# Attention output bias added to the stored x1 rows in DRAM by accumulating DMAs, replacing the per-load bias adds on Pool and DVE

A Trainium2 kernel in raw Bass, reviewed for correctness before it was run.

## The reference

~~~python
import numpy as np
import jax
import jax.numpy as jnp
def _softmax(x, axis=-1):
    return jax.nn.softmax(x, axis=axis)
def _gelu(x):
    return jax.nn.gelu(x, approximate=True)
def _silu(x):
    return jax.nn.silu(x)
def _sigmoid(x):
    return jax.nn.sigmoid(x)
def _layernorm(x, axis=-1, eps=1e-05):
    m = jnp.mean(x, axis=axis, keepdims=True)
    v = jnp.var(x, axis=axis, keepdims=True)
    return (x - m) / jnp.sqrt(v + eps)
def _scatter_add(tgt, idx, src, axis=0):
    return tgt.at[idx].add(src)
def _segment_sum(src, seg, n):
    return jax.ops.segment_sum(src, seg, n)
kernel_name = 'mk_xattn_ffn_d1_seqx_r2_a729a8'
def setup_inputs(seed: int=0):
    np.random.seed(seed)
    _w = jnp.asarray
    def _rec_inputs():
        import jax
        import jax.numpy as jnp
        _rk = jax.random.key(seed)
        x = 7.22e-05 + 1 * jax.random.normal(jax.random.fold_in(_rk, 1), (8, 1024, 512), jnp.float32)
        _lenS = 1024 - jax.random.randint(jax.random.fold_in(_rk, 7), (8,), 0, max(1, 1024 // 4) + 1, jnp.int32)
        _lenS2 = 64 - jax.random.randint(jax.random.fold_in(_rk, 8), (8,), 0, max(1, 64 // 4) + 1, jnp.int32)
        _ctx_768P = jax.random.normal(jax.random.fold_in(_rk, 11), (8, 16, 384), jnp.float32)
        _ctx_768c = jax.random.dirichlet(jax.random.fold_in(_rk, 511), 0.3 * jnp.ones((16,), jnp.float32), (8, 64))
        _ctx_768t = jnp.einsum('bsk,bkd->bsd', _ctx_768c, _ctx_768P)
        _ctx_768t = _ctx_768t * jax.lax.rsqrt(jnp.mean(jnp.square(_ctx_768t)) + 1e-12) * 0.953939
        ctx_768 = -0.000191848 + 0.999787 * (_ctx_768t + 0.3 * jax.random.normal(jax.random.fold_in(_rk, 611), (8, 64, 384), jnp.float32))
        return (x, ctx_768)
    x, ctx_768 = _rec_inputs()
    def _L0_xattn_setup():
        import jax, jax.numpy as jnp
        import numpy as np
        NUM_HEADS = 16
        CLAMP = 10000.0
        key = jax.random.key(seed)
        ks = jax.random.split(key, 8)
        B, Nq, Nkv, Cq, Ckv = (4, 1024, 1024, 512, 384)
        s_q = 1.0 / np.sqrt(Cq)
        s_kv = 1.0 / np.sqrt(Ckv)
        return {'query': jax.random.normal(ks[0], (B, Nq, Cq), jnp.float32), 'key_value': jax.random.normal(ks[1], (B, Nkv, Ckv), jnp.float32), 'Wq': jax.random.normal(ks[2], (Cq, Cq), jnp.float32) * s_q, 'bq': jnp.zeros((Cq,), jnp.float32), 'Wk': jax.random.normal(ks[3], (Ckv, Cq), jnp.float32) * s_kv, 'bk': jnp.zeros((Cq,), jnp.float32), 'Wv': jax.random.normal(ks[4], (Ckv, Cq), jnp.float32) * s_kv, 'bv': jnp.zeros((Cq,), jnp.float32), 'Wo': jax.random.normal(ks[5], (Cq, Cq), jnp.float32) * s_q, 'bo': jnp.zeros((Cq,), jnp.float32)}
    _L0_xattn_all = _L0_xattn_setup()
    _L0_xattn_in = {k: v for k, v in _L0_xattn_all.items() if k in ('Wq', 'bq', 'Wk', 'bk', 'Wv', 'bv', 'Wo', 'bo')}
    del _L0_xattn_all
    def _L0_ffn_setup():
        import jax, jax.numpy as jnp
        import numpy as np
        B, S, D_MODEL, D_FF = (4, 1024, 512, 2048)
        def _quantum_transform(hidden, theta, w_real, w_imag):
            imag = w_imag * jnp.sin(theta + hidden * 0.1)
            quantum_phase = jnp.cos(theta) * w_real + jnp.sin(theta) * w_imag
            return hidden + quantum_phase * imag * 0.1
        key = jax.random.key(seed)
        ks = jax.random.split(key, 8)
        return {'x': jax.random.normal(ks[0], (B, S, D_MODEL), dtype=jnp.float32), 'W1': jax.random.normal(ks[1], (D_MODEL, D_FF), dtype=jnp.float32) * (1.0 / np.sqrt(D_MODEL)), 'b1': jnp.zeros((D_FF,), dtype=jnp.float32), 'quantum_phases': jax.random.normal(ks[2], (D_FF,), dtype=jnp.float32) * (2.0 * np.pi), 'quantum_weights_real': jax.random.normal(ks[3], (D_FF,), dtype=jnp.float32) * 0.1, 'quantum_weights_imag': jax.random.normal(ks[4], (D_FF,), dtype=jnp.float32) * 0.1, 'W2': jax.random.normal(ks[5], (D_FF, D_MODEL), dtype=jnp.float32) * (1.0 / np.sqrt(D_FF)), 'b2': jnp.zeros((D_MODEL,), dtype=jnp.float32)}
    _L0_ffn_all = _L0_ffn_setup()
    _L0_ffn_in = {k: v for k, v in _L0_ffn_all.items() if k in ('W1', 'b1', 'quantum_phases', 'quantum_weights_real', 'quantum_weights_imag', 'W2', 'b2')}
    del _L0_ffn_all
    return {'x': x, 'ctx_768': ctx_768, 'L0_xattn_Wq': _L0_xattn_in['Wq'], 'L0_xattn_bq': _L0_xattn_in['bq'], 'L0_xattn_Wk': _L0_xattn_in['Wk'], 'L0_xattn_bk': _L0_xattn_in['bk'], 'L0_xattn_Wv': _L0_xattn_in['Wv'], 'L0_xattn_bv': _L0_xattn_in['bv'], 'L0_xattn_Wo': _L0_xattn_in['Wo'], 'L0_xattn_bo': _L0_xattn_in['bo'], 'L0_ffn_W1': _L0_ffn_in['W1'], 'L0_ffn_b1': _L0_ffn_in['b1'], 'L0_ffn_quantum_phases': _L0_ffn_in['quantum_phases'], 'L0_ffn_quantum_weights_real': _L0_ffn_in['quantum_weights_real'], 'L0_ffn_quantum_weights_imag': _L0_ffn_in['quantum_weights_imag'], 'L0_ffn_W2': _L0_ffn_in['W2'], 'L0_ffn_b2': _L0_ffn_in['b2']}
def reference(x, ctx_768, L0_xattn_Wq, L0_xattn_bq, L0_xattn_Wk, L0_xattn_bk, L0_xattn_Wv, L0_xattn_bv, L0_xattn_Wo, L0_xattn_bo, L0_ffn_W1, L0_ffn_b1, L0_ffn_quantum_phases, L0_ffn_quantum_weights_real, L0_ffn_quantum_weights_imag, L0_ffn_W2, L0_ffn_b2):
    import jax
    import jax.numpy as jnp
    def _L0_xattn_ref(query, key_value, Wq, bq, Wk, bk, Wv, bv, Wo, bo):
        import jax, jax.numpy as jnp
        import numpy as np
        NUM_HEADS = 16
        CLAMP = 10000.0
        B, Nq, Cq = query.shape
        Nkv = key_value.shape[1]
        H = NUM_HEADS
        D = Cq // H
        scale = D ** (-0.5)
        q = (query @ Wq + bq).reshape(B, Nq, H, D).transpose(0, 2, 1, 3)
        k = (key_value @ Wk + bk).reshape(B, Nkv, H, D).transpose(0, 2, 1, 3)
        v = (key_value @ Wv + bv).reshape(B, Nkv, H, D).transpose(0, 2, 1, 3)
        attn = jnp.einsum('bhqd,bhkd->bhqk', q, k) * scale
        attn = jnp.clip(attn, -CLAMP, CLAMP)
        attn = jax.nn.softmax(attn, axis=-1)
        attn = jnp.where(jnp.any(jnp.isnan(attn)), jnp.asarray(1.0 / Nkv, attn.dtype), attn)
        x = jnp.einsum('bhqk,bhkd->bqhd', attn, v).reshape(B, Nq, Cq)
        return x @ Wo + bo
    def _L0_ffn_ref(x, W1, b1, quantum_phases, quantum_weights_real, quantum_weights_imag, W2, b2):
        import jax, jax.numpy as jnp
        import numpy as np
        B, S, D_MODEL, D_FF = (4, 1024, 512, 2048)
        def _quantum_transform(hidden, theta, w_real, w_imag):
            imag = w_imag * jnp.sin(theta + hidden * 0.1)
            quantum_phase = jnp.cos(theta) * w_real + jnp.sin(theta) * w_imag
            return hidden + quantum_phase * imag * 0.1
        hidden = jnp.einsum('bsd,df->bsf', x, W1) + b1
        q = _quantum_transform(hidden, quantum_phases, quantum_weights_real, quantum_weights_imag)
        act = jax.nn.relu(q)
        return jnp.einsum('bsf,fd->bsd', act, W2) + b2
    x = x + _L0_xattn_ref(_layernorm(x, axis=-1), ctx_768, L0_xattn_Wq, L0_xattn_bq, L0_xattn_Wk, L0_xattn_bk, L0_xattn_Wv, L0_xattn_bv, L0_xattn_Wo, L0_xattn_bo)
    x = x + _L0_ffn_ref(_layernorm(x, axis=-1), L0_ffn_W1, L0_ffn_b1, L0_ffn_quantum_phases, L0_ffn_quantum_weights_real, L0_ffn_quantum_weights_imag, L0_ffn_W2, L0_ffn_b2)
    return x
_drawn_inputs = setup_inputs
def setup_inputs(seed=0):
    import zlib
    import numpy as np
    out = dict(_drawn_inputs(seed))
    spreads = {'L0_xattn_bq': (0.0, 0.385),
     'L0_xattn_bk': (0.0, 2.0),
     'L0_xattn_bv': (0.0, 0.1),
     'L0_xattn_bo': (0.0, 0.1),
     'L0_ffn_b1': (0.0, 0.1),
     'L0_ffn_b2': (0.0, 0.1)}
    factors = {'L0_ffn_quantum_phases': 8.0,
     'L0_ffn_quantum_weights_real': 42.361,
     'L0_ffn_quantum_weights_imag': 8.0}
    for name, (base, spread) in spreads.items():
        noise = np.random.default_rng([zlib.crc32(name.encode()), seed]).standard_normal(out[name].shape)
        drawn = base * np.exp(spread * noise) if base else spread * noise
        out[name] = jnp.asarray(drawn.astype(out[name].dtype))
    for name, factor in factors.items():
        out[name] = (out[name] * factor).astype(out[name].dtype)
    return out
~~~

## The kernel before

This version passed the check below.

Parts that the change does not touch are left out, as marked.

~~~python
from contextlib import ExitStack
import math
import numpy as np
import concourse.bass as bass
from concourse import mybir
F32 = mybir.dt.float32
F32R = mybir.dt.float32r
I32 = mybir.dt.int32
ALU = mybir.AluOpType
ACT = mybir.ActivationFunctionType
AX_X = mybir.AxisListType.X
P = 128
BANKS, BANK = 8, 512
B, N, C = 8, 1024, 512
HEADS, KEYS, CK = 16, 64, 384
FF = 2048
D = C // HEADS
SCALE = float(D) ** -0.5
CLAMP = 10000.0
EPS = 1e-5
TOK = 512
TILES = B * N // TOK
TPB = N // TOK
NB = TOK // P
KC = C // P
KK = CK // P
HG = P // D
GROUPS = TILES * KC
GB = TPB * KC
SG = HG * KEYS
PAIRS = HG // 2
FC = FF // P
HALF1 = FC // 2
FP = FC // 2
FFN_PAIRS = TILES // 2
PLAIN = 2
STEPS_F = (FFN_PAIRS - 1) * FP
PRODUCTS = ("P1", "P6", "P4", "P2", "P5", "P7", "P3")
NP = len(PRODUCTS)
OPERANDS = ("B11", "B21", "T1", "T2", "T4", "T3", "B22")
MOVING = {"P1": "B11", "P2": "B21", "P3": "B22", "P4": "T4", "P5": "T1", "P6": "T2", "P7": "T3"}
BANK_OF = {"P1": 0, "P2": 0, "P6": 1, "P7": 1, "P5": 2, "P3": 2, "P4": 3}
OPENS = ("P1", "P6", "P5", "P4")
OPERAND_SUMS = ("T1", "T2", "T4", "T3")
# ... lines 45 to 47 left out
ROUND = 1.5 * 2.0 ** 23
TWO_PI = 2.0 * math.pi
SIN_SCALE = 6.283185
PI_DOWN = 3.1415925
PI_A = 6.28125
PI_B = float(np.float32(np.round((TWO_PI - PI_A) * 2.0 ** 20) / 2.0 ** 20))
PI_C = TWO_PI - PI_A - PI_B
LAG_A = 2
LAG_B = 3
SCORE_BUFS = 3
STAGE = 2
LATE_STAGE = STAGE + NB
ACTS = LAG_B + 1
XBUFS = 2
O_BUFS = 7
STEPS_A = GROUPS + LAG_A + NB
SWEPT = FC - 2
XT_AT = (1, 2, 6, 8, 9, 10, 11)
FIRST_XT_AT = (24, 25, 29, 30, 31)
FIRST_SUMS_AT = (28, 29, 30, 31)
T_SUMS_AT = (4, 5, 7, 8)
SUMS_AT, SUMS_EACH = 2, 3
GUARDED = TILES - 2
CONSTS = 5
WARM = 30, 2
PAR_REDUCED = 19
S_BANKS = NB * SG // BANK
TURNED = 2
# ... lines 76 to 89 left out
LAST_Y_BANKS = (5, 4, 7, 6, 5, 4)
XT0_BANKS = (3, 4, 6, 7)
K_BANKS, K_STEPS = (2, 3, 7, 5), (None, None, None, 1)
V_BANKS, V_STEPS = (2, 6, 2, 6), (0, 0, 1, 3)
K_SPLIT_STEPS = (None, None, 0, 1)
V_SPLIT_STEPS, V_LO_STEPS = (0, 1, 2, 5), (1, 2, 4, 6)
WO_STEPS = (3, 4, 5, 5)
WO_BY_POOL = (1, 3)
WARM_BANK = 1
# ... lines 99 to 107 left out
def xattn_ffn(nc, x, ctxt, wq, bq, wk, bk, wv, bv, wo, bo, w1, b1, phases, w_real, w_imag,
# ... lines 109 to 113 left out
    with stack:
        def sem(name):
            return stack.enter_context(nc.semaphore(name))
        def sems(name, n):
            return [sem(f"{name}{i}") for i in range(n)]
        def sbuf(where, name, shape, dt=F32):
            return where.enter_context(nc.sbuf_tensor(name, shape, dt))
# ... lines 121 to 213 left out
        psum = stack.enter_context(nc.psum_tensor("psum", [P, BANKS, BANK], F32))
# ... lines 215 to 232 left out
        par_step = sem("par_step")
        x_in = sems("x_in", XBUFS)
        first_in = sems("first_in", NB)
        res_in, x1_stored = sems("res_in", NB), sems("x1_stored", NB)
        out_stored, last_stored = sems("out_stored", XBUFS), sem("last_stored")
        weights_in = sems("weights_in", W1_SLOTS)
        wq_in, wo_in, w1_in = weights_in[:KC], weights_in[KC:], weights_in
        stage_in = sems("stage_in", STAGE) + kt_stored
        w_hi_done, w_lo_done = sem("w_hi_done"), sem("w_lo_done")
        stats_done, eps_done, rstd_done, xn_done = (sem(n) for n in ("stats_done", "eps_done", "rstd_done", "xn_done"))
        stats_raw, shift_rows_done = sem("stats_raw"), sem("shift_rows_done")
        q_full_done, halves_done = sem("q_full_done"), sem("halves_done")
        x1_whole = sem("x1_whole")
        xt_psum, xt_hi_done, xt_lo_done = sem("xt_psum"), sem("xt_hi_done"), sem("xt_lo_done")
        q_psum, q_hi_done, q_lo_done = sem("q_psum"), sem("q_hi_done"), sem("q_lo_done")
        s_psum, clip_done, square_done = sem("s_psum"), sem("clip_done"), sem("square_done")
        top_done, shift_done, exp_done = sem("top_done"), sem("shift_done"), sem("exp_done")
        total_done, inv_done, prob_done = sem("total_done"), sem("inv_done"), sem("prob_done")
        pt_psum, pt_hi_done, pt_lo_done = sem("pt_psum"), sem("pt_hi_done"), sem("pt_lo_done")
# ... lines 252 to 261 left out
        sin_done, wave_done = sem("sin_done"), sem("wave_done")
        act_hi_done, act_lo_done = sem("act_hi_done"), sem("act_lo_done")
        f_psum, rows_psum, y2_done = sem("f_psum"), sem("rows_psum"), sem("y2_done")
        w2_stored, parts_stored, sums_stored = sems("w2_stored", W2_SLOTS), sems("parts_stored", 2), sems("sums_stored", 2)
        sum_raw_in, sums_done, sum_hi_done, sum_lo_done = sems("sum_raw_in", 2), sem("sums_done"), sem("sum_hi_done"), sem("sum_lo_done")
        t_done, xo_hi_done, xo_lo_done = sem("t_done"), sem("xo_hi_done"), sem("xo_lo_done")
        acc_in, acc_biased, b2_biased = sems("acc_in", 2), sem("acc_biased"), sem("b2_biased")
        rows_added, out_added = sems("rows_added", 2), sems("out_added", 2)
        SPLIT0 = 2 * KC
        ffn_chunks = [("w1", f) for f in range(HALF1)]
        for f in range(FC):
            ffn_chunks += [("w2", f)] + [("w1", HALF1 + f)] * (f < FC - HALF1)
        FFN_CHUNKS = len(ffn_chunks)
        w1_split = {f: SPLIT0 + n + 1 for n, (kind, f) in enumerate(ffn_chunks) if kind == "w1"}
# ... lines 276 to 301 left out
        def pair_summed(j):
            p, rest = divmod(j - SUMS_AT, SUMS_EACH)
            return p if 0 <= p < FP and not rest else None
        def x_loads(T):
            return 16 * ((T + 1) // XBUFS - (T >= TILES and T % XBUFS == 0))
        def stats_blocks(i):
            if i < 2:
                return i + 1, range(NB)
            t, n = divmod(i, KC)
            return t + 2, half_blocks(n) if t and n < 2 and t + 2 < TILES else range(0)
        def scaled_tile(i):
            T = i // KC + 2
            return 1 if i == 1 else T if i % KC == KC - 1 and T < TILES else None
        def half_rows(part):
            return slice(part * NB // 2, (part + 1) * NB // 2)
        def by_pair(row):
            return row.rearrange("p (g c) -> p g c", g=2)
        def half_blocks(part):
            return range(part * NB // 2, (part + 1) * NB // 2)
        SQ = 32
        moved_out = turn_dram.rearrange("h b j a y -> h a j b y")
        moved_in = turn_dram.rearrange("h b j a y -> h (b j) (a y)").rearrange("h p (q x) -> h p q x", q=KC * NB)
        kt_squares = kt[:].bitcast(F32).rearrange("p g s c -> p (g s c)")
        def rows_to_turn(T, half):
            return x_sb[T % XBUFS][:, 2 * half:2 * half + 2, :].rearrange("p n (k b j) -> p k b n j", k=KC, b=NB)
        def kt_turned(half):
            return kt_squares[:, half * 2 * C:(half + 1) * 2 * C].rearrange("p (b k n j) -> p k b n j", b=NB, k=KC, n=2)
# ... lines 329 to 338 left out
        TURNED_TILES = TILES - TURNED
# ... lines 340 to 346 left out
        PLACE = {"B11": raw_operand("B11"), "B21": raw_operand("B21"), "B12": raw_operand("B12"),
# ... lines 348 to 358 left out
        def chain_at(i, kind):
            return PLAIN * FC + 4 * i + kind
        def first_half(T, c):
            return 2 * FC * T + c
        def second_half(T, c):
            return 2 * FC * T + FC + c
        def plain_hid(j):
            return p1_sb[:] if j % 3 == 2 else hid[:, j % 3, :]
        def turned_at(T):
            return TURNED_TILES + T - 1
        def whole_rows(T, half):
            return NB + 2 * (T - 1) + half + 1
        def plain_events():
            order = []
            for j in range(PLAIN * FC):
                t, f = divmod(j, FC)
                order.append(("chunk", j))
                if f >= LAG_B:
# ... lines 377 to 407 left out
        def _(sp):
# ... lines 409 to 414 left out
            def load_x(t):
                if t >= XBUFS:
                    sp.wait_ge(xt_lo_done, KC * (t - XBUFS + 1))
                sp.dma_start(x_sb[t % XBUFS][:], x_rows[t]).then_inc(x_in[t % XBUFS], 16)
            def carry_out(T, half):
                sp.wait_ge(a_turned, 2 * (T - TURNED) + half + 1)
# ... lines 421 to 473 left out
            for blk in range(NB):
                sp.dma_start(x_sb[0][:, blk, :], x_rows[0][:, blk, :]).then_inc(first_in[blk], 16)
            sp.dma_start(ctxt_sb[:], ctxt.rearrange("(k p) n -> p k n", p=P)).then_inc(ctx_in, 16)
            sp.dma_start(wk_sb[:], wk.rearrange("(k p) c -> p k c", p=P)).then_inc(kw_in, 16)
# ... lines 478 to 497 left out
            for n in range(STAGE):
                load_chunk(n)
            sp.dma_start(bo_row[:], bo.partition_broadcast(P)).then_inc(bo_in, 16)
            load_x(3)
            store_values(2)
# ... lines 503 to 509 left out
            for n in range(TILES * NB):
# ... lines 511 to 529 left out
                sp.wait_ge(y_done, n + 1)
                sp.dma_start(x1_rows[t][:, blk, :], res[:, blk, :]).then_inc(x1_stored[blk], 16)
                if 0 < n < TILES * NB - NB + 1:
                    t1, blk1 = divmod(n + NB - 1, NB)
                    sp.wait_ge(x1_stored[blk1], 16 * t1)
                    sp.dma_start(res[:, blk1, :], x_rows[t1][:, blk1, :]).then_inc(res_in[blk1], 16)
                if blk == NB - 1 and t < HALF1:
                    load_chunk(STAGE + t)
                if blk == NB - 1 and HALF1 <= t < HALF1 + 2 * len(W1_PARTS):
                    store_part(0, t - HALF1)
                if n == NB * GUARDED + 1:
                    sp.wait_ge(guard_done, 1)
                    sp.wait_ge(xt_lo_done, KC * TILES)
                    for blk1 in range(NB):
                        sp.dma_start(x_sb[0][:, blk1, :], x1_rows[0][:, blk1, :]).then_inc(first_in[blk1], 16)
                    sp.dma_start(x_sb[1][:], x1_rows[1]).then_inc(x_in[1], 16)
            def rows_out(T, half):
                w = turned_at(T)
                sp.wait_ge(a_turned, 2 * w + half + 1)
# ... lines 549 to 590 left out
            def load_rows(T):
                if T == PLAIN:
                    sp.wait_ge(xt_psum, KC * (TURNED + 1))
                elif T == PLAIN + 1:
                    sp.wait_ge(xt_lo_done, KC * (TILES + 2))
                else:
                    sp.wait_ge(xo_lo_done, NP * (T // 2 - 2) + (NP if T % 2 else OPERANDS.index("T4") + 1))
                if T >= GUARDED:
                    sp.wait_ge(last_done, 2)
                    for blk in range(NB):
                        sp.wait_ge(x1_stored[blk], 16 * TILES)
                sp.dma_start(x_sb[T % 2][:], x1_rows[T]).then_inc(x_in[T % 2], 16)
            def load_acc(T):
                if T >= 2:
                    sp.wait_ge(out_stored[T % 2], 16 * (T // 2))
                elif T == 1:
                    sp.wait_ge(w_lo_done, SPLIT0 + FFN_CHUNKS)
                sp.dma_start(acc[:, T % 2], x1_rows[T]).then_inc(acc_in[T % 2], 16)
            def store_acc(T):
                sp.wait_ge(y2_done, NB * (T + 1))
                sp.dma_start(out_rows[T], acc[:, T % 2]).then_inc(out_stored[T % 2], 16)
            load_rows(2)
            sp.wait_ge(last_done, 2)
            for blk in range(NB):
                sp.wait_ge(x1_stored[blk], 16 * TILES)
            for n in later_chunks(1):
                load_chunk(n)
            for j in range(PLAIN * FC):
                for n in later_chunks(j + 2):
                    load_chunk(n)
                if j >= FC:
                    load_w2(j)
                if j == 2:
                    sp.dma_start(b2_row[:], b2.partition_broadcast(P)).then_inc(b2_in, 16)
                    load_acc(0)
                if 1 <= j <= FC:
# ... lines 627 to 698 left out
        def _(pool):
# ... lines 700 to 719 left out
                pool.tensor_tensor(v_parts[:, :, 1, :], by_pair(v_sb[:, n, :]), v_parts[:, :, 0, :].bitcast(F32), ALU.subtract)\
                    .then_inc(vn_lo_done, 1)
            def q_to_lo(i):
                pool.wait_ge(q_hi_done, i + 1)
                pool.tensor_tensor(q_lo[:, i % 2, :], q_full[:], q_hi[:, i % 2, :].bitcast(F32), ALU.subtract)\
                    .then_inc(q_lo_done, 1)
            def add_first_bias(n):
                pool.wait_ge(first_in[n], 32)
                if n == 0:
                    pool.wait_ge(bo_in, 16)
                pool.tensor_tensor(x_sb[0][:, n, :], x_sb[0][:, n, :], bo_row[:], ALU.add).then_inc(x1_whole, 1)
            def add_row_bias(T, half):
                blocks = slice(half * NB // 2, (half + 1) * NB // 2)
                pool.wait_ge(x_in[T % 2], x_loads(TILES + T))
                rows = x_sb[T % 2][:, blocks, :]
                pool.tensor_tensor(rows, rows, bo_row[:].unsqueeze(1).to_broadcast([P, NB // 2, C]), ALU.add)\
                    .then_inc(x1_whole, 1)
            rsqrt(0)
            def reduce_phase(dst, src, tmp, part, done):
                pool.tensor_scalar(tmp, src, 1.0 / TWO_PI, ROUND, ALU.mult, ALU.add).then_inc(par_step, 1)
                pool.wait_ge(par_step, done + 1)
                pool.tensor_scalar(tmp, tmp, ROUND, None, ALU.subtract).then_inc(par_step, 1)
                pool.wait_ge(par_step, done + 2)
                for n, two_pi_part in enumerate((PI_A, PI_B, PI_C)):
                    pool.tensor_scalar(part, tmp, -two_pi_part, None, ALU.mult).then_inc(par_step, 1)
                    pool.wait_ge(par_step, done + 3 + 2 * n)
                    pool.tensor_tensor(dst, dst if n else src, part, ALU.add).then_inc(par_step, 1)
                    pool.wait_ge(par_step, done + 4 + 2 * n)
            pool.wait_ge(par_in, 64)
            reduce_phase(red[:, 1, :], par[:, 0, :], red[:, 0, :], red[:, 5, :], 0)
            pool.tensor_scalar(red[:, 2, :], red[:, 1, :], math.pi / 2, None, ALU.add).then_inc(par_step, 1)
            pool.wait_ge(par_step, 9)
            reduce_phase(red[:, 7, :], red[:, 2, :], red[:, 0, :], red[:, 5, :], 9)
            pool.tensor_scalar(red[:, 3, :], red[:, 1, :], PI_DOWN, -PI_DOWN, ALU.min, ALU.max).then_inc(par_step, 1)
            pool.tensor_scalar(red[:, 4, :], red[:, 7, :], PI_DOWN, -PI_DOWN, ALU.min, ALU.max).then_inc(par_step, 1)
            pool.wait_ge(par_step, PAR_REDUCED)
            pool.tensor_scalar(red[:, 6, :], par[:, 3, :], 0.1, None, ALU.mult).then_inc(par_step, 1)
            pool.wait_ge(par_step, PAR_REDUCED + 1)
            pool.tensor_tensor(red[:, 2, :], red[:, 6, :], red[:, 1, :], ALU.add).then_inc(par_step, 1)
            pool.wait_ge(par_step, PAR_REDUCED + 2)
            pool.tensor_scalar(u_shift[:], red[:, 2, :], 1.0 / TWO_PI, None, ALU.mult).then_inc(par_step, 1)
            pool.tensor_scalar(p_shift[:], red[:, 1, :], 1.0 / TWO_PI, None, ALU.mult).then_inc(par_step, 1)
            def scale_rows(i):
                if i:
                    pool.wait_ge(inv_done, i)
                    rows = prob[:, (i - 1) % SCORE_BUFS]
                    pool.tensor_tensor(rows, rows, inv[:, (i - 1) % 2, :].unsqueeze(2)
                                       .to_broadcast([P, NB * HG, KEYS]), ALU.mult).then_inc(prob_done, 1)
            for i in range(GROUPS + 1):
                if i:
# ... lines 770 to 781 left out
                if i < GROUPS:
                    pool.wait_ge(top_done, i + 1)
                    rows = prob[:, i % SCORE_BUFS]
                    pool.tensor_tensor(rows, rows, top[:, i % 2, :].unsqueeze(2).to_broadcast([P, NB * HG, KEYS]),
                                       ALU.subtract).then_inc(shift_done, 1)
                if i + 1 < GROUPS and i not in (KC, KC + 1):
                    q_to_lo(i + 1)
                if scales_last(i):
                    scale_rows(i)
                if has_burst(i):
                    rsqrt(scaled_tile(i + 1))
                for k in WO_BY_POOL:
                    if WO_STEPS[k] == i:
                        pool.wait_ge(w_hi_done, KC + k + 1)
                        pool.tensor_tensor(wo_lo[:, k, :], res[:, k, :], wo_hi[:, k, :].bitcast(F32), ALU.subtract)\
                            .then_inc(w_lo_done, 1)
            pool.wait_ge(nan_count, 4)
            count = pool.alloc_register("rows_without_nan")
            pool.reg_load(count, ok_count[0:1, 0:1])
            fixed = [0, 0, 0]
            def loaded(tile, rows):
                pool.dma_start(tile, rows).then_inc(fix_in, 16)
                fixed[0] += 1
                pool.wait_ge(fix_in, 16 * fixed[0])
            def added(instruction):
                instruction.then_inc(fix_add, 1)
                fixed[1] += 1
                pool.wait_ge(fix_add, fixed[1])
            def stored(rows, tile):
                pool.dma_start(rows, tile).then_inc(fix_out, 16)
                fixed[2] += 1
                pool.wait_ge(fix_out, 16 * fixed[2])
            def uniform(n, rows, tile, u_row, room, b):
                loaded(tile, rows(x_rows))
                loaded(u_row, u_dram[b].partition_broadcast(P))
                added(pool.tensor_tensor(tile, tile, u_row.unsqueeze(1).to_broadcast([P, tile.shape[1], C]), ALU.add))
                for blk in range(tile.shape[1]):
                    row = tile[:, blk, :]
                    added(pool.tensor_scalar(room, row, 0.0, None, ALU.mult))
                    added(pool.tensor_scalar(room.bitcast(I32), room, 0.0, None, ALU.is_equal))
                    added(pool.tensor_tensor(row.bitcast(I32), row.bitcast(I32), room.bitcast(I32), ALU.mult))
                stored(rows(x1_rows), tile)
            def spoil(t):
                rows, outs, u_row = x_sb[0][:], x_sb[1][:], temps[:, 0, 0:C]
                loaded(rows, x_rows[t])
                loaded(u_row, u_dram[t // TPB].partition_broadcast(P))
                loaded(outs, out_rows[t])
                added(pool.tensor_tensor(rows, rows, u_row.unsqueeze(1).to_broadcast([P, NB, C]), ALU.add))
                added(pool.tensor_scalar(rows, rows, 0.0, None, ALU.mult))
                width = C
# ... lines 832 to 835 left out
                stored(out_rows[t], outs)
            def fold(tile, room, width, adds, moves):
                while width > 1:
                    width //= 2
                    pool.dma_start(room[0:width], tile[width:2 * width]).then_inc(mean_moved, 16)
                    moves += 1
                    pool.wait_ge(mean_moved, 16 * moves)
                    pool.tensor_tensor(tile[0:width], tile[0:width], room[0:width], ALU.add).then_inc(mean_step, 1)
                    adds += 1
                    pool.wait_ge(mean_step, adds)
                return adds, moves
            def mean_outputs():
# ... lines 848 to 850 left out
                for quad in range(B // NB):
                    for b in range(NB):
                        for s, to in enumerate((tile, room)):
# ... lines 854 to 856 left out
                            pool.wait_ge(mean_moved, 16 * moves)
                    pool.tensor_tensor(tile[0:KEYS], tile[0:KEYS], room[0:KEYS], ALU.add).then_inc(mean_step, 1)
                    adds += 1
                    pool.wait_ge(mean_step, adds)
                    adds, moves = fold(tile, room, KEYS, adds, moves)
                    pool.dma_start(u_quads[quad:quad + 1], tile[0:1]).then_inc(mean_moved, 16)
                    moves += 1
                    pool.wait_ge(mean_moved, 16 * moves)
                means = halves[:].rearrange("p h k -> p (h k)")[:, 0:KC * B].rearrange("p (k b) -> p k b", b=B)
                for k in range(KC):
# ... lines 867 to 869 left out
                    pool.wait_ge(mean_moved, 16 * moves)
                pool.tensor_scalar(means, means, 1.0 / KEYS, None, ALU.mult).then_inc(mean_step, 1)
                adds += 1
                pool.wait_ge(mean_step, adds)
# ... lines 874 to 877 left out
                for quad in range(B // NB):
                    for b in range(NB):
                        pool.tensor_tensor(tile[:], weights, means[:, :, NB * quad + b].unsqueeze(2).to_broadcast([P, KC, C]),
                                           ALU.mult).then_inc(mean_step, 1)
                        pool.wait_ge(mean_step, adds + 1)
                        pool.tensor_tensor(tile[:, 0:2, :], tile[:, 0:2, :], tile[:, 2:4, :], ALU.add).then_inc(mean_step, 1)
                        pool.wait_ge(mean_step, adds + 2)
                        pool.tensor_tensor(room[:, b, :], tile[:, 0, :], tile[:, 1, :], ALU.add).then_inc(mean_step, 1)
                        adds += 3
                        pool.wait_ge(mean_step, adds)
                    adds, moves = fold(room, tile, P, adds, moves)
                    pool.dma_start(u_quads[quad:quad + 1], room[0:1]).then_inc(mean_moved, 16)
                    moves += 1
                    pool.wait_ge(mean_moved, 16 * moves)
            with pool.If_ne(count, P):
                pool.wait_ge(xt_lo_done, KC * TILES)
                mean_outputs()
                for blk in range(NB):
                    pool.wait_ge(x1_stored[blk], 16 * GUARDED)
                for t in range(GUARDED):
                    uniform(t, lambda x: x[t], x_sb[0][:], x_sb[1][:, 0, :], x_sb[1][:, 1, :], t // TPB)
            pool.memset(ones[:], 1.0).then_inc(guard_done, 1)
            for n in range(NB):
                add_first_bias(n)
            rsqrt(TILES)
            pool.wait_ge(shift_rows_done, TILES + 1)
            for half in range(2):
                add_row_bias(1, half)
            spare = kt[:].bitcast(F32).rearrange("p g s c -> p (g s) c")
            with pool.If_ne(count, P):
                for blk in range(NB):
                    pool.wait_ge(x1_stored[blk], 16 * TILES)
                for m in range((TILES - GUARDED) * NB):
                    t, blk = GUARDED + m // NB, m % NB
                    uniform(GUARDED + m, lambda x: x[t][:, blk:blk + 1, :], spare[:, 0:1, :], spare[:, 1, :], spare[:, 2, :],
                            t // TPB)
            pool.memset(ones[:], 1.0).then_inc(last_done, 1)
            for j in range(FC + HALF1):
                pool.wait_ge(turns_done, j + 1)
                if j == 3:
                    rsqrt(TILES + 1)
                if j == 4:
                    pool.wait_ge(b2_in, 16)
                    pool.tensor_tensor(b2_row[:], b2_row[:], bo_row[:], ALU.add).then_inc(b2_biased, 1)
                    pool.wait_ge(b2_biased, 1)
                if pair_summed(j) is not None:
                    add_parts(pool, pair_summed(j))
                if j == 9:
                    rsqrt(TILES + 2)
                if j == 20:
                    rsqrt(TILES + 3)
            def add_row_bias_by_dma(T):
                pool.wait_ge(x_in[T % 2], x_loads(TILES + T))
                pool.dma_start(x_sb[T % 2][:], bo_row[:].unsqueeze(1).to_broadcast([P, NB, C]), accum_op=ALU.add)\
                    .then_inc(rows_added[T % 2], 16)
            def add_last_bias_by_dma(T):
                pool.wait_ge(acc_in[T % 2], 16 * (T // 2 + 1))
                pool.dma_start(acc[:, T % 2], b2_row[:].unsqueeze(1).to_broadcast([P, NB, C]), accum_op=ALU.add)\
                    .then_inc(out_added[T % 2], 16)
            for T in range(1, FFN_PAIRS):
                more = T + 1 < FFN_PAIRS
                if more:
                    add_row_bias_by_dma(2 * T + 2)
                add_last_bias_by_dma(2 * T)
                if more:
                    add_row_bias_by_dma(2 * T + 3)
                    rsqrt(TILES + 2 * T + 2)
                    rsqrt(TILES + 2 * T + 3)
                add_last_bias_by_dma(2 * T + 1)
            with pool.If_ne(count, P):
                for s in range(2):
                    pool.wait_ge(out_stored[s], 16 * (FFN_PAIRS - s))
# ... lines 950 to 953 left out
        def _(act):
# ... lines 955 to 965 left out
            def xt_to_hi(T, k, bank):
                act.wait_ge(xt_psum, min(T, TURNED) * KC + k + 1)
                act.activation(xt_hi[:, k, :], psum[:, bank, :], ACT.Copy).then_inc(xt_hi_done, 1)
            def layer_rows(T, blocks, half_done=None):
                if 0 < T < TILES:
                    act.wait_ge(x_in[T % XBUFS], x_loads(T))
                act.wait_ge(shift_rows_done, T + 1)
                for n in blocks:
                    rows = x_sb[T % XBUFS][:, n, :]
                    last = act.activation(rows, rows, ACT.Identity, bias=shift_rows[:, T % 2, n:n + 1],
                                          scale=rstd[:, T % 2, n:n + 1])
                last.then_inc(xn_done if NB - 1 in blocks or T == 0 else half_done, 1)
            def ffn_rows(T, half):
                layer_rows(TILES + T, half_blocks(half), rows_half)
# ... lines 980 to 997 left out
            act.activation(bq_sb[:], bq_sb[:], ACT.Copy, scale=SCALE).then_inc(bq_scaled, 1)
            act.wait_ge(first_in[0], 16)
            layer_rows(0, range(1))
            act.wait_ge(ctx_in, 16)
# ... lines 1002 to 1093 left out
            def operand_hi(T, j):
# ... lines 1095 to 1105 left out
                elif slot_of(j) < 2:
                    act.wait_ge(h_psum, PLAIN * FC)
                else:
                    act.wait_ge(h_psum, FC + HALF1)
# ... lines 1110 to 1136 left out
            def keep_p1(i):
                act.wait_ge(prod, at_prod(i, "P1"))
                if i == 0:
                    act.wait_ge(act_lo_done, PLAIN * FC - 2)
                act.wait_ge(v_done, i)
                act.activation(p1_sb[:], psum[:, BANK_OF["P1"], :], ACT.Copy).then_inc(p1_done, 1)
# ... lines 1143 to 1183 left out
            for j in range(PLAIN * FC):
# ... lines 1185 to 1200 left out
                if j == 0:
                    for blk in range(NB):
                        act.wait_ge(x1_stored[blk], 16 * TILES)
                    act.wait_ge(last_done, 2)
                for n in later_chunks(j):
# ... lines 1206 to 1247 left out
        def _(dve):
            def layer_stats(T, blocks):
                if T and T < TILES:
                    dve.wait_ge(x_in[T % XBUFS], x_loads(T))
                if T >= 2:
                    dve.wait_ge(shift_rows_done, T - 1)
                for n in blocks:
                    if T == TILES:
                        dve.wait_ge(x1_whole, n + 1)
                    elif T > TILES + PLAIN + 1:
                        dve.wait_ge(rows_added[T % 2], 16 * ((T - TILES) // 2 - 1))
                    elif T > TILES:
                        dve.wait_ge(x1_whole, whole_rows(T - TILES, n // 2))
                    if T == 0:
                        dve.wait_ge(first_in[n], 16)
                    dve.bn_stats(stats[:, T % 2, n, :], x_sb[T % XBUFS][:, n, :]).then_inc(stats_raw, 1)
                if NB - 1 in blocks:
                    dve.wait_ge(stats_raw, NB * (T + 1))
                    for n in range(NB):
                        last = dve.bn_aggr(mv[:, T % 2, n, :], stats[:, T % 2, n, :])
                    last.then_inc(stats_done, 1)
                    dve.wait_ge(stats_done, T + 1)
                    dve.tensor_scalar(var_eps[:, T % 2, :], mv[:, T % 2, :, 1], EPS, None, ALU.add)\
                        .then_inc(eps_done, 1)
            def layer_shift(T):
                dve.wait_ge(rstd_done, T + 1)
                dve.scalar_tensor_tensor(out=shift_rows[:, T % 2, :], in0=mv[:, T % 2, :, 0], scalar=-1.0,
                                         in1=rstd[:, T % 2, :], op0=ALU.mult, op1=ALU.mult)\
                    .then_inc(shift_rows_done, 1)
            def xt_to_lo(T, k, bank):
                dve.wait_ge(xt_hi_done, T * KC + k + 1)
# ... lines 1279 to 1310 left out
            layer_shift(0)
            dve.wait_ge(shift_rows_done, 1)
            for n in range(1, NB):
                last = dve.tensor_scalar(x_sb[0][:, n, :], x_sb[0][:, n, :], rstd[:, 0, n:n + 1],
# ... lines 1315 to 1550 left out
            def wave(q):
# ... lines 1552 to 1554 left out
                else:
                    i, kind = divmod(q - PLAIN * FC, 4)
                    f = 2 * (i % FP) + (kind in (1, 2))
                    if kind == 0:
                        dve.wait_ge(hid_done, PLAIN * FC + i + 1)
                    rows = hid[:, kind, :] if kind < 2 else late_hid[:, f, :]
                dve.wait_ge(sin_done, q + 1)
# ... lines 1562 to 1570 left out
            def add_outputs(T):
                for n in range(NB):
                    if T >= PLAIN:
                        dve.wait_ge(out_added[T % 2], 16 * (T // 2))
                    else:
                        dve.wait_ge(acc_biased, 2 * T + n // 2 + 1)
                    if n < NB - 1:
                        dve.wait_ge(rows_psum, (NB - 1) * T + n + 1)
                    else:
                        dve.wait_ge(f_psum, FC * (T + 1))
                    rows = acc[:, T % 2, n, :]
                    dve.tensor_tensor(rows, psum[:, Y2_BANK + n, :], rows, ALU.add).then_inc(y2_done, 1)
            def add_row_bias(T, half):
                dve.wait_ge(x_in[T % 2], x_loads(TILES + T))
                rows = x_sb[T % 2][:, half_rows(half), :]
                dve.tensor_tensor(rows, rows, bo_row[:].unsqueeze(1).to_broadcast([P, NB // 2, C]), ALU.add)\
                    .then_inc(x1_whole, 1)
            def add_last_bias(T, half):
                dve.wait_ge(acc_in[T % 2], 16 * (T // 2 + 1))
                if T == 0:
                    dve.wait_ge(b2_biased, 1)
                rows = acc[:, T % 2, half_rows(half), :]
                dve.tensor_tensor(rows, rows, b2_row[:].unsqueeze(1).to_broadcast([P, NB // 2, C]), ALU.add)\
                    .then_inc(acc_biased, 1)
            def operand_sum(T, name):
                j = OPERAND_SUMS.index(name)
                if name == "T1":
# ... lines 1598 to 1618 left out
            for j in range(PLAIN * FC):
# ... lines 1620 to 1629 left out
                if j in (1, 2):
                    layer_stats(TILES + 1, half_blocks(j - 1))
                if j == 3:
                    layer_shift(TILES + 1)
                if j in (5, 6):
                    turn_late_rows(1, j - 5)
                if j in (6, 7):
                    add_row_bias(2, j - 6)
                if j in (7, 8):
                    layer_stats(TILES + 2, half_blocks(j - 7))
                if j == 9:
                    layer_shift(TILES + 2)
                if j in (11, 12):
                    turn_late_rows(2, j - 11)
                if j in (13, 14):
                    add_last_bias(0, j - 13)
                if j in (18, 19):
                    add_row_bias(3, j - 18)
                    layer_stats(TILES + 3, half_blocks(j - 18))
                if j == 20:
                    layer_shift(TILES + 3)
                if j in (22, 23):
                    turn_late_rows(3, j - 22)
                if j:
                    positive_lo(j - 1)
                if j == 0:
                    for blk in range(NB):
                        dve.wait_ge(x1_stored[blk], 16 * TILES)
                    dve.wait_ge(last_done, 2)
                for n in later_chunks(j):
# ... lines 1660 to 1724 left out
        def _(pe):
# ... lines 1726 to 1778 left out
            for i in range(STEPS_A):
# ... lines 1780 to 1864 left out
                if 0 <= late < GROUPS:
# ... lines 1866 to 1872 left out
                    elif i > LAG_A + KC:
                        pe.wait_ge(y_done, i - LAG_A - KC)
                    for j in range(PAIRS):
                        pe.wait_ge(pt_lo_done, PAIRS * late + j + 1)
# ... lines 1877 to 1895 left out
            def strassen(i, name):
# ... lines 1897 to 1900 left out
                if name == "P1":
                    pe.wait_ge(hid_done, PLAIN * FC + i)
                elif name == "P6" and i:
                    pe.wait_ge(v_done, i)
# ... lines 1905 to 1954 left out
def kernel(x, ctx_768, L0_xattn_Wq, L0_xattn_bq, L0_xattn_Wk, L0_xattn_bk, L0_xattn_Wv, L0_xattn_bv, L0_xattn_Wo,
# ... lines 1956 to 1971 left out
    for name, a in laid_out.items():
        a = np.ascontiguousarray(a)
        arrays[f"in_{name}"] = a
        args.append(nc.dram_tensor(f"in_{name}", a.shape, mybir.dt.from_np(a.dtype), kind="ExternalInput").ap())
    out = nc.dram_tensor("out", (B, N, C), F32, kind="ExternalOutput").ap()
    x1_dram = nc.dram_tensor("x1_dram", (B * N, C), F32, kind="Internal").ap()
    v_dram = nc.dram_tensor("v_dram", (B, KEYS, 2, 2, 2 * P), F32, kind="Internal").ap()
    k_dram = nc.dram_tensor("k_dram", (P, KC, 2, B * KEYS), F32, kind="Internal").ap()
    u_dram = nc.dram_tensor("u_dram", (B, C), F32, kind="Internal").ap()
    turn_dram = nc.dram_tensor("turn_dram", (2, NB, P // NB, NB, 2 * C // NB), F32, kind="Internal").ap()
    w1s = nc.dram_tensor("w1s", (FP, NP, P, 4 * P), F32, kind="Internal").ap()
    w2s = nc.dram_tensor("w2s", (FC, P, 2 * C), F32, kind="Internal").ap()
# ... lines 1984 to 1987 left out
~~~

## The change

The attention output bias `bo` used to be added each time an x1 tile was loaded for the second layer norm, by Pool, by DVE or by an accumulating DMA into `x_sb`, and it was also folded into `b2_row` for the final sum. This version adds it once per tile, in DRAM. After the four blocks of a tile are stored, Pool issues one accumulating DMA from a broadcast `bo_row` into `x1_rows[t]`, and later loads wait on `x1_biased`. This takes elementwise work off Pool and DVE, drops `x1_whole`, `rows_added` and `b2_biased`, and leaves `b2_row` as plain `b2`.

~~~diff
--- before.py
+++ after.py
@@ -241,9 +241,8 @@
         w_hi_done, w_lo_done = sem("w_hi_done"), sem("w_lo_done")
         stats_done, eps_done, rstd_done, xn_done = (sem(n) for n in ("stats_done", "eps_done", "rstd_done", "xn_done"))
         stats_raw, shift_rows_done = sem("stats_raw"), sem("shift_rows_done")
         q_full_done, halves_done = sem("q_full_done"), sem("halves_done")
-        x1_whole = sem("x1_whole")
         xt_psum, xt_hi_done, xt_lo_done = sem("xt_psum"), sem("xt_hi_done"), sem("xt_lo_done")
         q_psum, q_hi_done, q_lo_done = sem("q_psum"), sem("q_hi_done"), sem("q_lo_done")
         s_psum, clip_done, square_done = sem("s_psum"), sem("clip_done"), sem("square_done")
         top_done, shift_done, exp_done = sem("top_done"), sem("shift_done"), sem("exp_done")
@@ -264,10 +263,10 @@
         f_psum, rows_psum, y2_done = sem("f_psum"), sem("rows_psum"), sem("y2_done")
         w2_stored, parts_stored, sums_stored = sems("w2_stored", W2_SLOTS), sems("parts_stored", 2), sems("sums_stored", 2)
         sum_raw_in, sums_done, sum_hi_done, sum_lo_done = sems("sum_raw_in", 2), sem("sums_done"), sem("sum_hi_done"), sem("sum_lo_done")
         t_done, xo_hi_done, xo_lo_done = sem("t_done"), sem("xo_hi_done"), sem("xo_lo_done")
-        acc_in, acc_biased, b2_biased = sems("acc_in", 2), sem("acc_biased"), sem("b2_biased")
-        rows_added, out_added = sems("rows_added", 2), sems("out_added", 2)
+        acc_in, acc_biased = sems("acc_in", 2), sem("acc_biased")
+        x1_biased, out_added = sem("x1_biased"), sems("out_added", 2)
         SPLIT0 = 2 * KC
         ffn_chunks = [("w1", f) for f in range(HALF1)]
         for f in range(FC):
             ffn_chunks += [("w2", f)] + [("w1", HALF1 + f)] * (f < FC - HALF1)
@@ -313,8 +312,11 @@
             T = i // KC + 2
             return 1 if i == 1 else T if i % KC == KC - 1 and T < TILES else None
         def half_rows(part):
             return slice(part * NB // 2, (part + 1) * NB // 2)
+        def biased_tile(i):
+            t, late = divmod(i - LAG_A - 2 * KC - 1, KC)
+            return t if t >= 0 and not late else None
         def by_pair(row):
             return row.rearrange("p (g c) -> p g c", g=2)
         def half_blocks(part):
             return range(part * NB // 2, (part + 1) * NB // 2)
@@ -365,10 +367,8 @@
         def plain_hid(j):
             return p1_sb[:] if j % 3 == 2 else hid[:, j % 3, :]
         def turned_at(T):
             return TURNED_TILES + T - 1
-        def whole_rows(T, half):
-            return NB + 2 * (T - 1) + half + 1
         def plain_events():
             order = []
             for j in range(PLAIN * FC):
                 t, f = divmod(j, FC)
@@ -538,8 +538,9 @@
                 if blk == NB - 1 and HALF1 <= t < HALF1 + 2 * len(W1_PARTS):
                     store_part(0, t - HALF1)
                 if n == NB * GUARDED + 1:
                     sp.wait_ge(guard_done, 1)
+                    sp.wait_ge(x1_biased, 16 * 2)
                     sp.wait_ge(xt_lo_done, KC * TILES)
                     for blk1 in range(NB):
                         sp.dma_start(x_sb[0][:, blk1, :], x1_rows[0][:, blk1, :]).then_inc(first_in[blk1], 16)
                     sp.dma_start(x_sb[1][:], x1_rows[1]).then_inc(x_in[1], 16)
@@ -596,16 +597,16 @@
                 else:
                     sp.wait_ge(xo_lo_done, NP * (T // 2 - 2) + (NP if T % 2 else OPERANDS.index("T4") + 1))
                 if T >= GUARDED:
                     sp.wait_ge(last_done, 2)
-                    for blk in range(NB):
-                        sp.wait_ge(x1_stored[blk], 16 * TILES)
+                sp.wait_ge(x1_biased, 16 * (T + 1))
                 sp.dma_start(x_sb[T % 2][:], x1_rows[T]).then_inc(x_in[T % 2], 16)
             def load_acc(T):
                 if T >= 2:
                     sp.wait_ge(out_stored[T % 2], 16 * (T // 2))
                 elif T == 1:
                     sp.wait_ge(w_lo_done, SPLIT0 + FFN_CHUNKS)
+                sp.wait_ge(x1_biased, 16 * (T + 1))
                 sp.dma_start(acc[:, T % 2], x1_rows[T]).then_inc(acc_in[T % 2], 16)
             def store_acc(T):
                 sp.wait_ge(y2_done, NB * (T + 1))
                 sp.dma_start(out_rows[T], acc[:, T % 2]).then_inc(out_stored[T % 2], 16)
@@ -722,19 +723,13 @@
             def q_to_lo(i):
                 pool.wait_ge(q_hi_done, i + 1)
                 pool.tensor_tensor(q_lo[:, i % 2, :], q_full[:], q_hi[:, i % 2, :].bitcast(F32), ALU.subtract)\
                     .then_inc(q_lo_done, 1)
-            def add_first_bias(n):
-                pool.wait_ge(first_in[n], 32)
-                if n == 0:
-                    pool.wait_ge(bo_in, 16)
-                pool.tensor_tensor(x_sb[0][:, n, :], x_sb[0][:, n, :], bo_row[:], ALU.add).then_inc(x1_whole, 1)
-            def add_row_bias(T, half):
-                blocks = slice(half * NB // 2, (half + 1) * NB // 2)
-                pool.wait_ge(x_in[T % 2], x_loads(TILES + T))
-                rows = x_sb[T % 2][:, blocks, :]
-                pool.tensor_tensor(rows, rows, bo_row[:].unsqueeze(1).to_broadcast([P, NB // 2, C]), ALU.add)\
-                    .then_inc(x1_whole, 1)
+            def add_bias_rows(t):
+                for blk in range(NB):
+                    pool.wait_ge(x1_stored[blk], 16 * (t + 1))
+                pool.dma_start(x1_rows[t], bo_row[:].unsqueeze(1).to_broadcast([P, NB, C]), accum_op=ALU.add)\
+                    .then_inc(x1_biased, 16)
             rsqrt(0)
             def reduce_phase(dst, src, tmp, part, done):
                 pool.tensor_scalar(tmp, src, 1.0 / TWO_PI, ROUND, ALU.mult, ALU.add).then_inc(par_step, 1)
                 pool.wait_ge(par_step, done + 1)
@@ -789,8 +784,12 @@
                 if scales_last(i):
                     scale_rows(i)
                 if has_burst(i):
                     rsqrt(scaled_tile(i + 1))
+                if biased_tile(i) == 0:
+                    pool.wait_ge(bo_in, 16)
+                if biased_tile(i) is not None:
+                    add_bias_rows(biased_tile(i))
                 for k in WO_BY_POOL:
                     if WO_STEPS[k] == i:
                         pool.wait_ge(w_hi_done, KC + k + 1)
                         pool.tensor_tensor(wo_lo[:, k, :], res[:, k, :], wo_hi[:, k, :].bitcast(F32), ALU.subtract)\
@@ -814,8 +813,9 @@
             def uniform(n, rows, tile, u_row, room, b):
                 loaded(tile, rows(x_rows))
                 loaded(u_row, u_dram[b].partition_broadcast(P))
                 added(pool.tensor_tensor(tile, tile, u_row.unsqueeze(1).to_broadcast([P, tile.shape[1], C]), ALU.add))
+                added(pool.tensor_tensor(tile, tile, bo_row[:].unsqueeze(1).to_broadcast([P, tile.shape[1], C]), ALU.add))
                 for blk in range(tile.shape[1]):
                     row = tile[:, blk, :]
                     added(pool.tensor_scalar(room, row, 0.0, None, ALU.mult))
                     added(pool.tensor_scalar(room.bitcast(I32), room, 0.0, None, ALU.is_equal))
@@ -891,23 +891,18 @@
                     pool.wait_ge(mean_moved, 16 * moves)
             with pool.If_ne(count, P):
                 pool.wait_ge(xt_lo_done, KC * TILES)
                 mean_outputs()
-                for blk in range(NB):
-                    pool.wait_ge(x1_stored[blk], 16 * GUARDED)
+                pool.wait_ge(x1_biased, 16 * GUARDED)
                 for t in range(GUARDED):
                     uniform(t, lambda x: x[t], x_sb[0][:], x_sb[1][:, 0, :], x_sb[1][:, 1, :], t // TPB)
             pool.memset(ones[:], 1.0).then_inc(guard_done, 1)
-            for n in range(NB):
-                add_first_bias(n)
             rsqrt(TILES)
-            pool.wait_ge(shift_rows_done, TILES + 1)
-            for half in range(2):
-                add_row_bias(1, half)
+            for t in range(GUARDED, TILES):
+                add_bias_rows(t)
             spare = kt[:].bitcast(F32).rearrange("p g s c -> p (g s) c")
             with pool.If_ne(count, P):
-                for blk in range(NB):
-                    pool.wait_ge(x1_stored[blk], 16 * TILES)
+                pool.wait_ge(x1_biased, 16 * TILES)
                 for m in range((TILES - GUARDED) * NB):
                     t, blk = GUARDED + m // NB, m % NB
                     uniform(GUARDED + m, lambda x: x[t][:, blk:blk + 1, :], spare[:, 0:1, :], spare[:, 1, :], spare[:, 2, :],
                             t // TPB)
@@ -917,31 +912,22 @@
                 if j == 3:
                     rsqrt(TILES + 1)
                 if j == 4:
                     pool.wait_ge(b2_in, 16)
-                    pool.tensor_tensor(b2_row[:], b2_row[:], bo_row[:], ALU.add).then_inc(b2_biased, 1)
-                    pool.wait_ge(b2_biased, 1)
                 if pair_summed(j) is not None:
                     add_parts(pool, pair_summed(j))
                 if j == 9:
                     rsqrt(TILES + 2)
                 if j == 20:
                     rsqrt(TILES + 3)
-            def add_row_bias_by_dma(T):
-                pool.wait_ge(x_in[T % 2], x_loads(TILES + T))
-                pool.dma_start(x_sb[T % 2][:], bo_row[:].unsqueeze(1).to_broadcast([P, NB, C]), accum_op=ALU.add)\
-                    .then_inc(rows_added[T % 2], 16)
             def add_last_bias_by_dma(T):
                 pool.wait_ge(acc_in[T % 2], 16 * (T // 2 + 1))
                 pool.dma_start(acc[:, T % 2], b2_row[:].unsqueeze(1).to_broadcast([P, NB, C]), accum_op=ALU.add)\
                     .then_inc(out_added[T % 2], 16)
             for T in range(1, FFN_PAIRS):
                 more = T + 1 < FFN_PAIRS
-                if more:
-                    add_row_bias_by_dma(2 * T + 2)
                 add_last_bias_by_dma(2 * T)
                 if more:
-                    add_row_bias_by_dma(2 * T + 3)
                     rsqrt(TILES + 2 * T + 2)
                     rsqrt(TILES + 2 * T + 3)
                 add_last_bias_by_dma(2 * T + 1)
             with pool.If_ne(count, P):
@@ -1252,13 +1238,11 @@
                 if T >= 2:
                     dve.wait_ge(shift_rows_done, T - 1)
                 for n in blocks:
                     if T == TILES:
-                        dve.wait_ge(x1_whole, n + 1)
-                    elif T > TILES + PLAIN + 1:
-                        dve.wait_ge(rows_added[T % 2], 16 * ((T - TILES) // 2 - 1))
+                        dve.wait_ge(first_in[n], 32)
                     elif T > TILES:
-                        dve.wait_ge(x1_whole, whole_rows(T - TILES, n // 2))
+                        dve.wait_ge(x_in[T % 2], x_loads(T))
                     if T == 0:
                         dve.wait_ge(first_in[n], 16)
                     dve.bn_stats(stats[:, T % 2, n, :], x_sb[T % XBUFS][:, n, :]).then_inc(stats_raw, 1)
                 if NB - 1 in blocks:
@@ -1579,17 +1563,12 @@
                     else:
                         dve.wait_ge(f_psum, FC * (T + 1))
                     rows = acc[:, T % 2, n, :]
                     dve.tensor_tensor(rows, psum[:, Y2_BANK + n, :], rows, ALU.add).then_inc(y2_done, 1)
-            def add_row_bias(T, half):
-                dve.wait_ge(x_in[T % 2], x_loads(TILES + T))
-                rows = x_sb[T % 2][:, half_rows(half), :]
-                dve.tensor_tensor(rows, rows, bo_row[:].unsqueeze(1).to_broadcast([P, NB // 2, C]), ALU.add)\
-                    .then_inc(x1_whole, 1)
             def add_last_bias(T, half):
                 dve.wait_ge(acc_in[T % 2], 16 * (T // 2 + 1))
                 if T == 0:
-                    dve.wait_ge(b2_biased, 1)
+                    dve.wait_ge(b2_in, 16)
                 rows = acc[:, T % 2, half_rows(half), :]
                 dve.tensor_tensor(rows, rows, b2_row[:].unsqueeze(1).to_broadcast([P, NB // 2, C]), ALU.add)\
                     .then_inc(acc_biased, 1)
             def operand_sum(T, name):
@@ -1632,10 +1611,8 @@
                 if j == 3:
                     layer_shift(TILES + 1)
                 if j in (5, 6):
                     turn_late_rows(1, j - 5)
-                if j in (6, 7):
-                    add_row_bias(2, j - 6)
                 if j in (7, 8):
                     layer_stats(TILES + 2, half_blocks(j - 7))
                 if j == 9:
                     layer_shift(TILES + 2)
@@ -1643,9 +1620,8 @@
                     turn_late_rows(2, j - 11)
                 if j in (13, 14):
                     add_last_bias(0, j - 13)
                 if j in (18, 19):
-                    add_row_bias(3, j - 18)
                     layer_stats(TILES + 3, half_blocks(j - 18))
                 if j == 20:
                     layer_shift(TILES + 3)
                 if j in (22, 23):
~~~

## The check

The check is the build for the chip, then a run in the instruction-level simulator with its race detector on. The run must end, and the outputs must be finite and agree with the reference within bounds. The ways it can end:

A. it passes
B. a data race: two accesses to the same memory (SBUF, PSUM or DRAM) that nothing orders, a PSUM bank conflict among them
C. a semaphore race: a wait that different increments can meet, or an increment or clear that is not ordered with a wait and can change what the wait sees
D. deadlock or hang: instructions wait on each other for ever, whether the build finds the cycle, the simulator stops, or the run times out
E. NaN or inf turns up in an output or on the way
F. wrong values: finite, but they differ from the reference by more than the check allows
G. a read of memory that was never written or still holds another tile's data, or an access out of bounds
H. the build refuses the kernel: no space, an operand or instruction that the hardware rules do not allow, or a check of the builder such as low-precision accumulation
I. the chip stops the program with an error

## The review, before the run

**`x1_biased`: least trust.** `add_bias_rows(t)` ends in `.then_inc(x1_biased, 16)` for each of the 16 tiles, all on one semaphore. `biased_tile(i)` is divmod(i - 11, 4), so tiles 0..13 go out at i = 11, 15, ..., 63. Tiles 14 and 15 follow `guard_done`. Before each DMA Pool waits only for `x1_stored[blk]` at 16*(t+1). It never waits for the previous accumulate to finish, so no wait orders the completion of DMA t before that of DMA t+1.

The readers wait for intermediate counts. At n == 57, SP does `sp.wait_ge(guard_done, 1)` and then `sp.wait_ge(x1_biased, 16 * 2)`. By then 14 accumulates have been issued, worth 224 increments, and any 32 of them satisfy the wait. `load_rows(2)` waits for 48 and `load_acc(0)` for 16, each with up to 256 possible. The only waits for everything issued so far are 16*GUARDED and 16*TILES. Both sit inside `If_ne(count, P)`, which clean data skips.

The Trainium skill's page "DMA: Bandwidth & Descriptors" says a DMA's 16 increments come from engines that finish independently. It asks for one semaphore per transfer in flight, because a later transfer's early increments can fill an earlier one's count. Several other semaphores of the kernel respect this: `first_in` and `x1_stored` are per block, while `x_in`, `acc_in`, `out_added` and the deleted `rows_added` are per parity, with consumption between uses. Program distance makes the right timing likely, but no edge enforces it. The checker could pass this only if it takes one Pool queue's DMAs to complete in order.

**DRAM x1 rows.** SP's stores precede the accumulate through `x1_stored`. Each such count is unambiguous, because SP waits for the earlier store of a block before reloading `res` for the next. Tiles touch disjoint bytes, so accumulates do not collide. The loads that follow are ordered only by the doubtful semaphore. A checker without a semaphore rule would report a DRAM race there.

**`x_sb` loads.** `layer_stats` now waits directly on the loads. For T = 16 it uses `first_in[n]` at 32, the second load. For T = 17, `x_loads` gives 16*9 = 144: eight input loads plus one x1 load. For T = 18 it gives 128: seven input loads (tile 0 used `first_in`) plus one. These match. ACT follows through `shift_rows_done`.

**`rstd`, `stats`.** Pool lost its waits on `x_in` and on `shift_rows_done` at TILES+1. DVE's statistics carry the same load dependency into `eps_done`, so the order survives if `rsqrt` waits on `eps_done`; its body is not shown.

**Deadlock.** Pool's wait at i = 4t+11 needs y blocks through 4t+3, which PE produces by about step 4t+9. Pool has already finished its part of those groups. Tile 13 needs stores through n = 55, and SP blocks on `guard_done` only at n = 57. Tiles 14 and 15 need n through 63, which follow SP's two-tile load. No cycle was found, though some SP loop lines are hidden.

**Values.** acc is now (x1 + bo) + b2 + FFN, where it was x1 + (b2 + bo) + FFN. The layer norm sees x1 + bo in both. `uniform` gained the same bias. `add_last_bias` waits on `b2_in`, and nothing now rewrites `b2_row`.

**Build, reads.** The F32 accumulate is on the Pool queue, which the skill allows into HBM, and the broadcast source form was used before. `bo_in` is awaited before tile 0. The x1 rows are written before the accumulate reads them. Counts top out at 256, as `x1_stored` already did.

Chances: A 22, B 8, C 61, D 3, E 1, F 1, G 1, H 3, I 0.
Forecast: C

## The result

The version failed with a semaphore race.

~~~text
SemaphoreRace: SP (I-765) waits for semaphore $250 x1_biased >= 32, which can be met by Pool (I-2976) (incremented it to 16), Pool (I-3020) (incremented it to 32) and also by Pool (I-3501) (incremented it to 208), Pool (I-3540) (incremented it to 224): on hardware the wait may pass after either.
~~~

## The repair

A later version passed the same check. Against the failing version:

~~~diff
--- before.py
+++ after.py
@@ -721,18 +721,20 @@
                 pool.tensor_tensor(v_parts[:, :, 1, :], by_pair(v_sb[:, n, :]), v_parts[:, :, 0, :].bitcast(F32), ALU.subtract)\
                     .then_inc(vn_lo_done, 1)
             def q_to_lo(i):
                 pool.wait_ge(q_hi_done, i + 1)
                 pool.tensor_tensor(q_lo[:, i % 2, :], q_full[:], q_hi[:, i % 2, :].bitcast(F32), ALU.subtract)\
                     .then_inc(q_lo_done, 1)
             def add_bias_rows(t):
                 for blk in range(NB):
                     pool.wait_ge(x1_stored[blk], 16 * (t + 1))
+                if t:
+                    pool.wait_ge(x1_biased, 16 * t)
                 pool.dma_start(x1_rows[t], bo_row[:].unsqueeze(1).to_broadcast([P, NB, C]), accum_op=ALU.add)\
                     .then_inc(x1_biased, 16)
             rsqrt(0)
             def reduce_phase(dst, src, tmp, part, done):
                 pool.tensor_scalar(tmp, src, 1.0 / TWO_PI, ROUND, ALU.mult, ALU.add).then_inc(par_step, 1)
                 pool.wait_ge(par_step, done + 1)
                 pool.tensor_scalar(tmp, tmp, ROUND, None, ALU.subtract).then_inc(par_step, 1)
                 pool.wait_ge(par_step, done + 2)
                 for n, two_pi_part in enumerate((PI_A, PI_B, PI_C)):
~~~

## Why

**The fault.** All sixteen accumulating DMAs into `x1_rows` share one counter. `add_bias_rows(t)` waits four times on `x1_stored[blk]` for `16 * (t + 1)`. It then issues the DMA with `.then_inc(x1_biased, 16)`. Those waits order DMA t after the stores of tile t. On the ordinary path no line orders DMA t after the completion of DMA t-1.

**The order of events.** `biased_tile(i)` gives tiles 0 to 13 at i = 11, 15, ..., 63, all inside Pool's loop over groups. After that loop Pool reaches `pool.memset(ones[:], 1.0).then_inc(guard_done, 1)`. By then it has issued 14 accumulates, worth 14 × 16 = 224 increments, and nothing on the ordinary path has made Pool wait for any of them.

At `if n == NB * GUARDED + 1:` SP waits for `guard_done`, then `sp.wait_ge(x1_biased, 16 * 2)`. That 32 is meant to say that tiles 0 and 1 carry their bias. Tiles 0 and 1 can bring the count to 32, but so can increments of later tiles still in flight.

**The message.** It names a wait for 32 and increments to 16 and 32, which are tiles 0 and 1 in issue order. It also names increments to 208 = 13 × 16 and 224 = 14 × 16, which are tiles 12 and 13. The figure 224 is exactly what Pool has issued when `guard_done` rises, so the wait at n == 57 is the best fit. `load_acc(1)` also waits for 32. It comes after `last_done` has reached 2, though, and by then all sixteen DMAs are issued and the count can go to 256. Why the message lists only these four increments is not shown.

Other waits have the same weakness, among them 16 in `load_acc(0)` and 48 in `load_rows(2)`. The message names only one wait.

**The repair.** Two lines are added to `add_bias_rows`:

`if t:` and `pool.wait_ge(x1_biased, 16 * t)`.

Before DMA t is issued, every one of the t earlier DMAs has delivered its 16 increments, so at most one of these accumulates is in flight. The count cannot pass `16 * t` before DMA t starts. It reaches `16 * (t + 1)` only when DMA t has fully landed. SP's 32 can now be met only by tile 1, with tile 0 already complete. The same holds for every `16 * (T + 1)` in `load_rows` and `load_acc`.

This cures the fault: the readers' waits now mean what they say. The new wait adds no cycle, since the DMA it waits for has already been issued and passed its own waits.

The repair changes nothing else. The remaining parts of the change that ran therefore passed as they stood: the moved statistics waits, the plain `b2_row` and the removed Pool and DVE adds. The extra add in `uniform` was only built, since clean data skips its `If_ne` blocks. What the extra wait costs Pool in time is not shown.

## On a chip

Yes, it could do harm: the Trainium skill's DMA page says that when DMAs in flight share a semaphore, a later one's early increments can complete an earlier one's count, and it reports stale data read this way on trn2. Here SP could then load x1 rows that still lack the bias, giving wrong values. In this kernel tiles 0 and 1 are issued long before the wait at n == 57, so how often it would happen on a chip is not shown.

## The review in hindsight

The forecast was right. The deciding step was to ask what Pool waits for between two accumulates: "It never waits for the previous accumulate to finish", followed by the count of 14 × 16 = 224 increments against a wait for 32. The message shows the same wait value and the same 224.

One statement was too broad. The review says that the only waits for everything issued so far are `16*GUARDED` and `16*TILES`, both inside `If_ne(count, P)`. By the formula `16 * (T + 1)`, `load_rows` and `load_acc` would also wait for 256 at T = 15, outside that block. This does not rescue the early waits, so the conclusion stands.

The 22 per cent left on a pass rested on a checker that takes one queue's DMAs to finish in order, and the message rules that out.

## What to carry to other kernels

When several DMAs raise one semaphore, compare each wait's value with the total of all increments that may already be issued when it is reached. Unless every transfer that the wait does not count was issued only after the full count of the counted ones had arrived, a wait below that total does not say which transfers have landed, however far apart they stand in the program. Wait for that total, give each transfer in flight its own semaphore, or make the issuing engine wait for the full earlier count before it issues the next, as the two lines of this repair do.
